# A change to a kernel

A Trainium2 kernel in raw Bass. Each change is traced through the code before it is run; then its result is given, and at the end why.

## The inputs

From the reference program:

~~~python
kernel_name = 'mk_decoder_postln_d1_seqx_r8_e7f242'
~~~

The reference program's inputs, by name, type and shape:

~~~text
x: float32 [32, 128, 128]
ctx_1024: float32 [32, 77, 128]
L0_attn_Wq: float32 [128, 128]
L0_attn_bq: float32 [128]
L0_attn_Wk: float32 [128, 128]
L0_attn_bk: float32 [128]
L0_attn_Wv: float32 [128, 128]
L0_attn_bv: float32 [128]
L0_attn_Wo: float32 [128, 128]
L0_attn_bo: float32 [128]
L0_xattn_W_Q: float32 [16, 128, 64]
L0_xattn_W_K: float32 [16, 128, 64]
L0_xattn_W_V: float32 [16, 128, 64]
L0_xattn_W_O: float32 [1024, 128]
L0_ffn_Wr: float32 [128, 8]
L0_ffn_W1: float32 [8, 128, 512]
L0_ffn_b1: float32 [8, 512]
L0_ffn_W2: float32 [8, 512, 128]
L0_ffn_b2: float32 [8, 128]
~~~

## The kernel

This version passes the check below. Parts that the changes do not touch are left out, as marked.

~~~python
from collections import namedtuple
from contextlib import ExitStack
import concourse.bass as bass
from concourse import mybir
ALU = mybir.AluOpType
ACT = mybir.ActivationFunctionType
AX = mybir.AxisListType
F32 = mybir.dt.float32
F32R = mybir.dt.float32r
BF16 = mybir.dt.bfloat16
I32 = mybir.dt.int32
P = 128
B = 32
PAIRS = B // 2
KEYS = 77
HEADS = 16
DK = 64
HK = HEADS * KEYS
CH = -(-HK // P)
HKP = CH * P
# ... lines 21 to 26 stand in the diff
ROW = P + E
RING_BANKS = 4
# ... lines 29 to 82 left out
TOKENS = B * P
TOPK = max(4, -(-2 * TOKENS // E))
SB = TOPK // P
# ... lines 86 to 90 left out
ROUNDS = 15
# ... lines 92 to 106 left out
def fills_before(at, name):
    bank = bank_of(at, name)
# ... lines 109 to 120 left out
def wait(eng, sem, count):
    if isinstance(count, int) and count <= 0:
        return
    eng.wait_ge(sem, count)
def wait_apart(eng, sem, count, passed):
    wait(eng, sem, count)
    if not isinstance(count, int):
        eng.sem_inc(passed, 1)
def attention_steps(eng, step):
    def at(p, first, nth, turn=None):
# ... lines 131 to 138 left out
def decoder_layer(nc, x, ctx_1024, ctx_rest, WqWkWo, Wv, bqkv, bo, W_Q, W_K, W_V, W_O, Wr, W1, b1, W2, b2, out):
    ctx = ExitStack()
    with ctx:
        def sb(name, shape, dt=F32):
            return ctx.enter_context(nc.sbuf_tensor(name, shape, dt))
        def sem(name):
            return ctx.enter_context(nc.semaphore(name))
        PS = ctx.enter_context(nc.psum_tensor("PS", [P, 8, 512], F32))
        ring = [PS[:, 3 + k, :] for k in range(RING_BANKS)]
        small = PS[:, 7, :]
        ident = sb("ident", [P, P])
        ones = sb("ones", [P, P])
        mhalf = sb("mhalf", [P, 2])
        wv = sb("wv", [P, P])
        brow = sb("brow", [1, P + E * P])
        bcol = sb("bcol", [P, 3])
# ... lines 155 to 164 stand in the diff
            halves = [part(f"heads_{k}", [P, 2 * HEADS, P], F32R) for k in ("hi", "lo")]
            cT = [part(f"cT_{k}", [P, 4 * KEYS], F32R) for k in ("hi", "lo")]
            cmain = [part(f"cmain_{k}", [P, 2, 2 * KEYS_MAIN], F32R) for k in ("hi", "lo")]
            VOeven = part("VOeven", [P, 2 * HKP])
# ... lines 169 to 176 stand in the diff
        xboth = [sb(f"xboth{k}", [P, 2, 2, P]) for k in range(2)]
        xin = [t[:, 0, :, :] for t in xboth]
        xT = [t[:, 1, :, :] for t in xboth]
        cin = sb("cin", [P, 4 * KEYS])
        crin = sb("crin", [P, REST])
# ... lines 182 to 200 left out
        hid = shared3[:, 0:FC * TOPK].rearrange("p (c t) -> p c t", c=FC)
# ... lines 202 to 221 left out
        x2T = sb("x2T", [P, 2, P])
# ... lines 223 to 229 left out
        count = sb("count", [P, 2, 3 + 4], BF16)
        group = sb("group", [P, P], BF16)
        groupi = sb("groupi", [P, P], I32)
        passed = sb("passed", [P, 3 + 4])
# ... lines 234 to 239 left out
        thr8 = sb("thr8", [E, E])
        thrb = sb("thrb", [P, E])
        before = sb("before", [P, P], BF16)
# ... lines 243 to 249 left out
        sloti = sb("sloti", [P, E, B], I32)
        slotlo = sb("slotlo", [P, E, B], I32)
        slothi = sb("slothi", [P, E, B], I32)
        iota = sb("iota", [P, P], I32)
# ... lines 254 to 256 left out
        hot8 = sb("hot8", [P, B, SB], BF16)
        tokens = sb("tokens", [P, B, SB, 2], BF16)
        idx = sb("idx", [P, E, SB], I32)
        zeros = sb("zeros", [P, 2 * P])
        stf = sb("stf", [P, B, 6])
        mvf = sb("mvf", [P, B, 2])
# ... lines 263 to 268 stand in the diff
        wv_in = sem("wv_in")
        small_in = sem("small_in")
# ... lines 271 to 316 left out
        w1_in = sem("w1_in")
        w2_in = sem("w2_in")
# ... lines 319 to 327 stand in the diff
        summed = sem("summed")
        thr8_done = sem("thr8_done")
        thrb_full = sem("thrb_full")
# ... lines 331 to 336 left out
        gathered = [[sem(f"gathered{b}_{h}") for h in range(SB)] for b in range(3)]
        xeT_full = sem("xeT_full")
        xeT_done = sem("xeT_done")
        hid_full = sem("hid_full")
        hid_done = sem("hid_done")
        ye_full = sem("ye_full")
        ye_added = sem("ye_added")
        ye_done = sem("ye_done")
        cleared = sem("cleared")
        scattered = [sem(f"scattered{k}") for k in range(2)]
        fin_x = sem("fin_x")
        landed_in = [sem(f"landed_in{c}") for c in range(B // 4)]
        landed_added = sem("landed_added")
# ... lines 350 to 354 left out
        fin_pool = sem("fin_pool")
# ... lines 356 to 362 stand in the diff
        def ring_wait_free(eng, at, name):
            wait(eng, free[bank_of(at, name)], fills_before(at, name))
        def ring_wait_full(eng, at, name):
            wait(eng, full[bank_of(at, name)], fills_before(at, name) + 1)
# ... lines 367 to 372 stand in the diff
        FOLD = SETUP.index(("fold", 0))
# ... lines 374 to 379 left out
        def setup_copy(k, copy):
            kind, g = SETUP[k]
# ... lines 382 to 404 left out
        def halves_of(at, name, copy):
            kind, u = name
# ... lines 407 to 412 left out
        def rest_half(name):
            kind, u = name
# ... lines 415 to 417 left out
        def _(sp):
# ... lines 419 to 421 left out
            for k, w in enumerate((W_Q, W_K)):
                sp.dma_start(wheadsT[:, k, :, :], w).then_inc(heads_in[k], 16)
            sp.dma_start(wv[:, :], Wv).then_inc(wv_in, 16)
            sp.dma_start(wheadsT[:, 2, :, :], W_V).then_inc(heads_in[2], 16)
            sp.dma_start(won[:, :, :], W_O).then_inc(wo_in, 16)
# ... lines 427 to 455 left out
            def load_rest(at, q, odd, stores):
# ... lines 457 to 459 left out
                to = VO[odd]
# ... lines 461 to 467 stand in the diff
                tab = table.rearrange("(t q e) d -> q t e d", e=2, t=P)
                sp.dma_start(tab[q, :, :, 0:P], x2[parity][:, :, :]).then_inc(stored[parity], 16)
            def step(at):
# ... lines 471 to 485 left out
                if runs("cross", first):
# ... lines 487 to 507 stand in the diff
                    if e:
                        sp.wait_ge(landed_added, B // 4 * (e - 1) + c + 1)
                    sp.dma_start(landed[:, 4 * c:4 * c + 4, :], rows[:, 4 * c:4 * c + 4, :]).then_inc(landed_in[c], 16)
            for c in range(B // 4):
                sp.wait_ge(fin_done, sum(by_act(k) for k in range(c + 1)))
# ... lines 513 to 515 left out
                sp.dma_start(out[:, 4 * c:4 * c + 4, :],
                             fin[:, 4 * c:4 * c + 4, :]).then_inc(out_done, 16)
# ... lines 518 to 526 stand in the diff
        def _(pool):
            pool.memset(ident[:, :], 0.0).then_inc(consts, 1)
            pool.memset(ones[:, :], 1.0).then_inc(consts, 1)
# ... lines 530 to 533 left out
            pool.iota(iota[:, :], [[1, P]], base=0, channel_multiplier=0).then_inc(consts, 1)
            pool.iota(iotab[:, :], [[1, B]], base=0, channel_multiplier=0).then_inc(consts, 1)
            pool.iota(iotap[:, :], [[1, 1]], base=0, channel_multiplier=B).then_inc(consts, 1)
            pool.memset(three[:, 3:4], 0).then_inc(consts, 1)
            pool.iota(three[:, 0:3], [[1, 3]], base=1, channel_multiplier=0).then_inc(consts, 1)
            pool.iota(shifts[:, 0:LEFTS], [[-2, LEFTS]], base=answer_shift(0), channel_multiplier=0).then_inc(consts, 1)
            pool.iota(shifts[:, LEFTS:ROUNDS], [[2, ROUNDS - LEFTS]], base=-answer_shift(LEFTS),
                      channel_multiplier=0).then_inc(consts, 1)
            pool.memset(count[:, :, 3:7], float(TOPK)).then_inc(consts, 1)
            pool.iota(groupi[:, :], [[1, P]], base=0, channel_multiplier=E - 1).then_inc(consts, 1)
# ... lines 544 to 554 left out
            def step(at):
# ... lines 556 to 565 left out
                def main_keys():
                    if parity == 0:
                        wait_apart(pool, ct_lo, nth + 2, passed_pool)
                    if first == 0:
                        ring_wait_full(pool, at, ("VO first", 3))
# ... lines 571 to 599 left out
            def gather(e, first=0, end=SB):
                pool.wait_ge(idx_done, e + 1)
                if e == 0:
                    pool.wait_ge(gates_stored, 16)
                    for k in range(2):
                        pool.wait_ge(stored[k], 16 * PAIRS // 2)
                if e >= 3:
                    pool.wait_ge(ye_done, 2 * (e - 2))
                for h in range(first, end):
                    pool.indirect_dma_start(xg[:, e % 3, h, :], None, table,
                                            bass.IndirectOffsetOnAxis(ap=idx[:, e, h:h + 1], axis=0)
# ... lines 611 to 639 stand in the diff
            for c in range(B // 4):
# ... lines 641 to 643 left out
                pool.tensor_tensor(rsf[:, 4 * c:4 * c + 4], vef[:, 4 * c:4 * c + 4],
                                   mhalf[:, 0:1].to_broadcast([P, 4]), ALU.pow).then_inc(fin_rstd, 1)
# ... lines 646 to 648 left out
        def _(act):
            act.dma_start(brow[:, 0:P], bo.rearrange("(a n) -> a n", a=1)).then_inc(small_in, 16)
            act.dma_start(bcol[:, :], bqkv).then_inc(small_in, 16)
            act.dma_start(wr[:, :], Wr).then_inc(route_in, 16)
            act.dma_start(b1T[:, :], b1).then_inc(route_in, 16)
            act.dma_start(brow[:, P:P + E * P], b2.rearrange("(a e) d -> a (e d)", a=1)).then_inc(route_in, 16)
            def set_up(dst, src, scale):
                if isinstance(dst, tuple):
                    dst = dst[0]
                act.activation(dst, src, ACT.Copy, scale=scale).then_inc(setup_act, 1)
# ... lines 659 to 663 left out
            def copy(at, name, dst, src):
                ring_wait_full(act, at, name)
                act.activation(dst, src, ACT.Copy).then_inc(free[bank_of(at, name)], 1)
            def step(at):
                p, first, nth, turn = at
                parity, phase = first % 2, first % PHASES
                def bank(name):
                    return ring[bank_of(at, name)]
# ... lines 672 to 682 left out
                def copy_half(name, src, dst, last):
                    if not last:
                        ring_wait_full(act, at, name)
# ... lines 686 to 695 left out
                def x1_transposed():
                    wait(act, self_full, 4 * (p + 1) + 4)
                    act.activation(x1T[:, :, :].rearrange("p e t -> p (e t)"), small[:, 0:2 * P],
                                   ACT.Copy).then_inc(self_free, 1)
# ... lines 700 to 711 left out
                def queries_copy():
                    ring_wait_full(act, at, "QK")
                    if first == -1:
                        act.wait_ge(bq_done, 1)
                    act.activation(qT[:, :, :].rearrange("p e t -> p (e t)"), bank("QK")[:, 0:2 * P], ACT.Identity,
                                   bias=bq[:, 0:1], scale=SELF_SCALE)
                    act.activation(kT[:, :, :].rearrange("p e t -> p (e t)"), bank("QK")[:, 2 * P:4 * P], ACT.Identity,
                                   bias=bcol[:, 1:2]).then_inc(free[bank_of(at, "QK")], 1)
                def own_values_copy():
                    copy(at, "V", vs[:, :, :].rearrange("p e t -> p (e t)"), bank("V")[:, 0:2 * P])
                def rest_keys(n):
                    wait(act, cr_in, 16 * n)
                    act.activation(crest[0][:, :], crin[:, :], ACT.Copy).then_inc(cr_hi, 1)
# ... lines 725 to 753 left out
                if runs("ahead", first):
                    wait(act, c_in, 16 * (nth + 2))
                    act.activation(cT[0][:, :], cin[:, :], ACT.Copy).then_inc(ct_hi, 1)
# ... lines 757 to 770 left out
                    self_pT()
# ... lines 772 to 778 stand in the diff
                    heads_copy(mine[3:6])
# ... lines 780 to 795 left out
                if first == PAIRS - 1:
# ... lines 797 to 799 left out
            act.activation(bq[:, :], bcol[:, 0:1], ACT.Copy, scale=SELF_SCALE).then_inc(bq_done, 1)
# ... lines 801 to 823 stand in the diff
                    act.activation(fin[:, b, :], fin[:, b, :], ACT.Identity, bias=nmf[:, b:b + 1],
                                   scale=rsf[:, b:b + 1]).then_inc(fin_done, 1)
        @block.vector
        def _(dve):
            dve.wait_ge(consts, 9)
            for r in range(ROUNDS + 1):
                shift = max(2 * (ROUNDS - 1 - r), 0)
# ... lines 831 to 842 left out
            dve.tensor_scalar(group[:, :], groupi[:, :], 0.0, None, ALU.is_equal).then_inc(group_done, 1)
            def set_up(dst, src, scale):
                if isinstance(dst, tuple):
                    dve.scalar_tensor_tensor(out=dst[1], in0=src, scalar=scale, in1=dst[0].bitcast(F32),
                                             op0=ALU.mult, op1=ALU.subtract).then_inc(setup_dve, 1)
# ... lines 848 to 857 left out
            def link(i):
                links[0] += 1
                i.then_inc(chain, 1)
                dve.wait_ge(chain, links[0])
# ... lines 862 to 865 left out
            def gates_divided(a, z):
# ... lines 867 to 869 left out
                dve.tensor_tensor(gates[:, a:z, :], gates[:, a:z, :], grcp[:, a:z].unsqueeze(2).to_broadcast([P, z - a, E]),
                                  ALU.mult).then_inc(gates_done, 1)
            def step(at):
                p, first, nth, turn = at
                parity, phase = first % 2, first % PHASES
                def second_norm(q, e, par, earlier):
                    wait(dve, rstd2, 2 * q + e + 1)
                    wait(dve, stored[par], 16 * earlier)
                    dve.tensor_scalar(x2[par][:, e, :], r2[:, e, :], mv2[:, e, 0:1], rs2[:, e:e + 1],
                                      ALU.subtract, ALU.mult).then_inc(x2_done, 1)
# ... lines 880 to 929 left out
                def copy(name, dst, src):
                    ring_wait_full(dve, at, name)
                    dve.tensor_copy(dst, src).then_inc(free[bank_of(at, name)], 1)
# ... lines 933 to 1006 left out
                if first == PAIRS - 1:
                    ring_wait_copied(dve, At(PAIRS - 2, PAIRS - 2, None, None), "LG")
# ... lines 1009 to 1015 left out
            ring_wait_copied(dve, At(PAIRS, PAIRS, PAIRS // 2, None), "LG")
            gates_shifted(B - 4, B)
            gates_divided(B - 4, B)
# ... lines 1019 to 1024 stand in the diff
                    i = dve.tensor_scalar(above[:, j, :], gatesT[:, :], now[:, j:j + 1].bitcast(F32), None,
                                          ALU.is_ge, ALU.add, accum_out=count[:, r % 2, j:j + 1])
# ... lines 1027 to 1036 stand in the diff
                    scalar=shifts[:, r:r + 1], in1=nextpat[:, :],
                    op0=ALU.logical_shift_left if r < LEFTS else ALU.logical_shift_right, op1=ALU.bitwise_xor))
# ... lines 1039 to 1045 stand in the diff
                dve.tensor_tensor(taken[:, a:z, 0, :], g[:, a:z, :], t[:, a:z, :], ALU.is_gt)
# ... lines 1047 to 1053 stand in the diff
                link(dve.tensor_tensor_scan(totals[:, part], keep[:, :, :].rearrange("p n b -> p (n b)")[:, part],
                                            whole, 0.0, ALU.mult, ALU.add))
                link(dve.tensor_tensor(slot2[:, a:z, :, :].rearrange(flat), earlier, totals[:, part], ALU.add))
                link(dve.scalar_tensor_tensor(out=slot[:, a:z, :, :].rearrange(flat),
                                              in0=slot2[:, a:z, :, :].rearrange(flat), scalar=-NONE,
                                              in1=taken[:, a:z, :, :].rearrange(flat), op0=ALU.add, op1=ALU.mult))
                link(dve.scalar_tensor_tensor(out=sloti[:, a:z, :], in0=slot[:, a:z, 0, :], scalar=NONE,
# ... lines 1061 to 1063 left out
            def one_hots(e):
# ... lines 1065 to 1070 left out
                dve.tensor_scalar(tokens[:, :, :, 1], hot8[:, :, :], pcol[:, 0:1], None, ALU.mult).then_inc(tokens_done, 1)
                for q in range(4):
                    b = B // 4 * q
                    dve.tensor_tensor(onehot[:, b:b + B // 4, :], columns.unsqueeze(1).to_broadcast([P, B // 4, P]),
                                      slotlo[:, e, b:b + B // 4].unsqueeze(2).to_broadcast([P, B // 4, P]),
                                      ALU.is_equal).then_inc(onehot_done, 1)
            def make_idx(e):
                dve.wait_ge(list_full, e + 1)
                with nc.allow_low_precision(reason="numbers of tokens are whole and below 2 ** 24"):
# ... lines 1080 to 1086 stand in the diff
                    y = y_bank(e, n // 4, n % 4)
                    dve.tensor_tensor(y, y, b2b[:, e, :], ALU.add).then_inc(ye_added, 1)
                    dve.wait_ge(ye_added, blocks_through(e, n))
                    dve.wait_ge(gathered[e % 3][n], 16 * (e // 3 + 1))
                    dve.tensor_scalar(ye[:, e % 2, n, :], y, xg[:, e % 3, n, P + e:P + e + 1], None,
                                      ALU.mult).then_inc(ye_done, 1)
            def results(e, h):
                if e >= 2:
                    dve.wait_ge(scattered[e % 2], 16 * SB * (e // 2))
                dve.wait_ge(ye_full, 2 * e + h + 1)
                y = PS[:, 1 + h, :].rearrange("p (s d) -> p s d", d=P)
                dve.tensor_tensor(y, y, b2b[:, e:e + 1, :].to_broadcast([P, 4, P]), ALU.add).then_inc(ye_added, 1)
                dve.wait_ge(ye_added, 2 * e + h + 1)
                for s in range(4 * h, 4 * h + 4):
                    dve.wait_ge(gathered[e % 3][s], 16 * (e // 3 + 1))
# ... lines 1102 to 1110 stand in the diff
                        dve.wait_ge(landed_added, B // 4 * (e - 1) + c + 1)
                    dve.tensor_tensor(fin[:, 4 * c:4 * c + 4, :], fin[:, 4 * c:4 * c + 4, :],
                                      landed[:, 4 * c:4 * c + 4, :], ALU.add).then_inc(landed_added, 1)
            take(0, 1)
            slots(0, 1)
            one_hots(0)
# ... lines 1117 to 1150 stand in the diff
                    i = dve.bn_stats(stf[:, b, :], fin[:, b, :])
                link(i)
                for b in range(4 * c, 4 * c + 4):
                    i = dve.bn_aggr(mvf[:, b, :], stf[:, b, :])
                link(i)
                dve.tensor_scalar(vef[:, 4 * c:4 * c + 4], mvf[:, 4 * c:4 * c + 4, 1:2].rearrange("p b a -> p (b a)"), EPS,
                                  None, ALU.add).then_inc(fin_var, 1)
# ... lines 1158 to 1165 left out
        def _(pe):
# ... lines 1167 to 1172 left out
            def set_up_unit(k):
                kind, g = SETUP[k]
                for earlier in range(k - 1, -1, -1):
                    if SETUP_BANK[earlier] == SETUP_BANK[k]:
                        setup_wait_copied(pe, earlier)
                        break
                bank = PS[:, SETUP_BANK[k], :]
# ... lines 1180 to 1198 left out
            def step(at):
# ... lines 1200 to 1216 left out
                def values(name):
                    kind, u = name
# ... lines 1219 to 1222 left out
                def rest_values(name):
                    kind, u = name
# ... lines 1225 to 1233 left out
                def cross_pT(q, e):
                    wait(pe, pn_done, 2 * q + e + 1)
                    for g, (a, b) in enumerate(GROUPS):
                        name = ("P2T", e, g)
                        bank = unit(name)
# ... lines 1239 to 1242 left out
                def cross_out(e, par):
                    name = ("AV2", e)
                    bank = unit(name)
# ... lines 1246 to 1253 left out
                def router():
                    bank = unit("LG")
# ... lines 1256 to 1275 left out
                def project_queries():
                    bank = unit("QK")
# ... lines 1278 to 1284 left out
                def project_values():
                    bank = unit("V")
# ... lines 1287 to 1364 left out
                if post:
                    wait(pe, x2_done, 2 * (p - 1) + 2)
                    bank = unit("x2T")
# ... lines 1368 to 1395 left out
            for k in range(RING_BANKS):
# ... lines 1397 to 1425 stand in the diff
                    pe.wait_ge(idx_done, e)
                for b in range(B):
                    if b % (B // 4) == 0:
# ... lines 1429 to 1434 stand in the diff
                    pe.wait_ge(xeT_done, 2 * (e - 1) + h + 1)
                for s in range(4):
                    pe.wait_ge(gathered[e % 3][4 * h + s], 16 * (e // 3 + 1))
                    i = pe.transpose(PS[:, 3 + h, s * P:(s + 1) * P], xg[:, e % 3, 4 * h + s, 0:P], ident[:, :])
                i.then_inc(xeT_full, 1)
# ... lines 1440 to 1497 stand in the diff
    x = a["x"].reshape(PAIRS, 2, P, P)
    heads = {name: a[f"L0_xattn_{name}"].reshape(HEADS // 2, 2, P, DK).transpose(1, 3, 0, 2).reshape(P, HEADS // 2, P)
             for name in ("W_Q", "W_K", "W_V")}
    return {
        "x": _np.stack([x.transpose(0, 2, 1, 3), x.transpose(0, 3, 1, 2)], axis=2),
        "ctx_1024": a["ctx_1024"].reshape(B // 4, 4, KEYS, P).transpose(0, 3, 1, 2).reshape(B // 4, P, 4 * KEYS),
        "ctx_rest": a["ctx_1024"][:, KEYS_MAIN:, :].reshape(PAIRS // PHASES, 2 * PHASES, KEYS_REST, P).transpose(
# ... lines 1505 to 1534 left out
~~~

## The check

Each version is built for the chip and then run in the instruction-level simulator with its race detector on. The run must end, and the outputs must be finite and agree with the reference within bounds. A version can fail by a data race, a semaphore race, a deadlock, NaN or inf, wrong values, a read of memory that it has not written, or a refusal by the build. The simulator fills memory that was never written with NaN and refuses most reads of bytes that still belong to an earlier tile.

## Change 1, to the kernel above

~~~diff
--- before.py
+++ after.py
@@ -21,6 +21,10 @@
 E = 8
 F = 512
 FC = F // P
+LISTED = E - 1
+DENSE = E - 1
+GROUPS_OF_FOUR = B // 4
+IN_ROUTING = 6
 EPS = 1e-5
 SELF_SCALE = -1.0 / 8.0
 CROSS_SCALE = 1.0 / 8.0
@@ -155,10 +159,12 @@
         bq = sb("bq", [P, 1])
         shared1 = sb("shared1", [P, 3 * SB * ROW])
         xg = shared1[:, :].rearrange("p (b s n) -> p b s n", b=3, s=SB)
-        won = sb("won", [P, HEADS // 2, P])
+        with ExitStack() as set_up_only:
+            won = set_up_only.enter_context(nc.sbuf_tensor("won", [P, HEADS // 2, P], F32))
+            wheadsT = set_up_only.enter_context(nc.sbuf_tensor("wheadsT", [P, 3, HEADS // 2, P], F32))
+        xall = sb("xall", [P, B, P])
         wT = sb("wT", [P, 3, P])
         wvo = sb("wvo", [P, 2, P])
-        wheadsT = sb("wheadsT", [P, 3, HEADS // 2, P])
         with ExitStack() as attention:
             def part(name, shape, dt=F32):
                 return attention.enter_context(nc.sbuf_tensor(name, shape, dt))
@@ -169,8 +175,8 @@
         MT = [t[:, 0:HEADS, :] for t in halves]
         NN = [t[:, HEADS:2 * HEADS, :] for t in halves]
         fin = sb("fin", [P, B, P])
-        w1 = sb("w1", [P, E, F])
-        w2 = sb("w2", [P, E, FC, P])
+        w1 = sb("w1", [P, LISTED, F])
+        w2 = sb("w2", [P, LISTED, FC, P])
         wr = sb("wr", [P, E])
         b1T = sb("b1T", [P, E * FC])
         b2b = sb("b2b", [P, E, P])
@@ -263,6 +269,9 @@
         vef = sb("vef", [P, B])
         rsf = sb("rsf", [P, B])
         nmf = sb("nmf", [P, B])
+        w1d = sb("w1d", [P, F])
+        w2d = sb("w2d", [P, FC, P])
+        weight = sb("weight", [P, B])
         self_in = sem("self_in")
         heads_in = [sem(f"heads_in{k}") for k in range(3)]
         wo_in = sem("wo_in")
@@ -319,9 +328,14 @@
         g_sub = sem("g_sub")
         g_exp = sem("g_exp")
         gates_done = sem("gates_done")
+        wd_in = sem("wd_in")
+        dense_full = sem("dense_full")
+        dense_out = sem("dense_out")
+        dense_added = sem("dense_added")
         late_full = sem("late_full")
         group_done = sem("group_done")
         late_done = sem("late_done")
+        columns_done = sem("columns_done")
         gates_stored = sem("gates_stored")
         gatesT_full = sem("gatesT_full")
         counted = sem("counted")
@@ -356,7 +370,7 @@
         fin_dve = sem("fin_dve")
         out_done = sem("out_done")
         table = nc.dram_tensor("table", [TOKENS, ROW], F32, kind="Internal").ap()
-        spread = [nc.dram_tensor(f"spread{e}", [TOKENS, P], F32, kind="Internal").ap() for e in range(E)]
+        spread = [nc.dram_tensor(f"spread{e}", [TOKENS, P], F32, kind="Internal").ap() for e in range(LISTED)]
         rest = nc.dram_tensor("rest", [PAIRS // PHASES, 2 * PHASES, HEADS, KEYS_REST, P], F32, kind="Internal").ap()
         rest_pairs = rest.rearrange("r (q e) (c h) k d -> (r q) (h k) e c d", e=2, c=2)
         to_clear = [t.rearrange("(q p e) d -> q p (e d)", q=PAIRS, p=P) for t in spread]
@@ -367,6 +381,9 @@
         def ring_wait_copied(eng, at, name):
             wait(eng, free[bank_of(at, name)], fills_before(at, name) + 1)
         HID_BANKS = (5, 6)
+        def hidden_before(e):
+            return FC * IN_ROUTING + 2 * FC * e + FC * sum(e > k for k in TAIL)
+        TAIL = {1: IN_ROUTING, 2: IN_ROUTING + 1}
         CONSTS = 21
         SETUP = [("M", g) for g in range(4)] + [("fold", 0)] + [("N", g) for g in range(4)]
         SETUP_BANK = [0, 1, 2, 0, 1, 2, 0, 1, 2]
@@ -461,7 +478,7 @@
                 for e in range(2):
                     sp.dma_start(to[0:REST, e, 8:10, :], rest_pairs[q][:, e, :, :]).then_inc(rest_in[odd], 16)
             def clear(q):
-                for e in range(E):
+                for e in range(LISTED):
                     sp.dma_start(to_clear[e][q], zeros[:, :]).then_inc(cleared, 16)
             def store(q, parity):
                 wait_apart(sp, x2_done, 2 * q + 2, passed_sp)
@@ -487,21 +504,24 @@
                     clear(p)
                 if runs("post", first):
                     store(p - 1, 1 - parity)
+                if first == PAIRS - 3:
+                    sp.dma_start(w1d[:, :], W1[:, DENSE, :]).then_inc(wd_in, 16)
+                    sp.dma_start(w2d[:, :, :], W2[:, DENSE, :, :]).then_inc(wd_in, 16)
                 if runs("rest 1", first):
                     store_rest(at, 0)
                 if runs("rest 2", first):
                     store_rest(at, 1)
             sp.wait_ge(consts, 18)
             attention_steps(sp, step)
-            sp.dma_start(w1[:, :, :], W1).then_inc(w1_in, 16)
-            sp.dma_start(w2[:, :, :, :], W2).then_inc(w2_in, 16)
+            sp.dma_start(w1[:, :, :], W1[:, 0:LISTED, :]).then_inc(w1_in, 16)
+            sp.dma_start(w2[:, :, :, :], W2[:, 0:LISTED, :, :]).then_inc(w2_in, 16)
             for k in range(2):
                 sp.wait_ge(stored[k], 16 * PAIRS // 2)
             sp.wait_ge(gates_done, 2)
             by_token = table.rearrange("(t b) d -> t b d", t=P)
             sp.dma_start(by_token[:, :, P:ROW], gates[:, :, :]).then_inc(gates_stored, 16)
             sp.dma_start(fin[:, :, :], by_token[:, :, 0:P]).then_inc(fin_x, 16)
-            for e in range(E):
+            for e in range(LISTED):
                 sp.wait_ge(scattered[e % 2], 16 * SB * (e // 2 + 1))
                 rows = spread[e].rearrange("(t b) d -> t b d", t=P)
                 for c in range(B // 4):
@@ -518,9 +538,9 @@
             sp.wait_ge(gates_stored, 16)
             sp.wait_ge(out_done, 16 * (B // 4))
         def blocks_through(e, n):
-            return 2 * e + 1 + (n if e == E - 1 else n // 4)
+            return 2 * e + 1 + (n if e == LISTED - 1 else n // 4)
         def y_bank(e, h, s):
-            if e == E - 1:
+            if e == LISTED - 1:
                 return PS[:, (1, 2, 3, 4)[s], h * P:(h + 1) * P]
             return PS[:, 1 + h, s * P:(s + 1) * P]
         @block.gpsimd
@@ -611,29 +631,29 @@
                                             ).then_inc(gathered[e % 3][h], 16)
             def scatter(e):
                 if e == 0:
-                    pool.wait_ge(cleared, 16 * E * PAIRS)
+                    pool.wait_ge(cleared, 16 * LISTED * PAIRS)
                 for h in range(SB):
                     pool.wait_ge(ye_done, blocks_through(e, h))
                     pool.indirect_dma_start(spread[e], bass.IndirectOffsetOnAxis(ap=idx[:, e, h:h + 1], axis=0),
                                             ye[:, e % 2, h, :], None).then_inc(scattered[e % 2], 16)
             gather(0)
             gather(1)
-            for e in range(E):
-                if e + 2 < E - 1:
+            for e in range(LISTED):
+                if e + 2 < LISTED - 1:
                     gather(e + 2)
-                elif e + 2 == E - 1:
-                    gather(E - 1, 0, SB - 2)
+                elif e + 2 == LISTED - 1:
+                    gather(LISTED - 1, 0, SB - 2)
                 scatter(e)
-                if e + 2 == E - 1:
-                    gather(E - 1, SB - 2, SB)
+                if e + 2 == LISTED - 1:
+                    gather(LISTED - 1, SB - 2, SB)
             def fin_last_batch(c):
                 pool.wait_ge(fin_rstd, c + 1)
                 b = 4 * c + 3
                 pool.tensor_scalar(fin[:, b, :], fin[:, b, :], mvf[:, b, 0:1], rsf[:, b:b + 1],
                                    ALU.subtract, ALU.mult).then_inc(fin_pool, 1)
             def add_last(c):
-                pool.wait_ge(landed_added, B // 4 * (E - 1))
-                pool.wait_ge(landed_in[c], 16 * E)
+                pool.wait_ge(landed_added, B // 4 * (LISTED - 1))
+                pool.wait_ge(landed_in[c], 16 * LISTED)
                 pool.tensor_tensor(fin[:, 4 * c:4 * c + 4, :], fin[:, 4 * c:4 * c + 4, :],
                                    landed[:, 4 * c:4 * c + 4, :], ALU.add).then_inc(last_by_pool, 1)
             add_last(LAST_BY_POOL[0])
@@ -772,7 +792,9 @@
                 if cross:
                     cross_pT(0)
                 if post:
-                    copy(at, "x2T", x2T[:, :, :].rearrange("p e t -> p (e t)"), bank("x2T")[:, 0:2 * P])
+                    ring_wait_full(act, at, "x2T")
+                    act.activation(x2T[:, :, :].rearrange("p e t -> p (e t)"), bank("x2T")[:, 0:2 * P], ACT.Copy)
+                    copy(at, "x2T", xall[:, bass.ds(2 * (p - 1), 2), :].rearrange("p e t -> p (e t)"), bank("x2T")[:, 0:2 * P])
                 if cross:
                     cross_exp(1)
                 if heads:
@@ -801,23 +823,40 @@
             attention_steps(act, step)
             act.wait_ge(g_sub, 2)
             act.activation(gates[:, B - 4:B, :], gates[:, B - 4:B, :], ACT.Exp).then_inc(g_exp, 1)
-            act.wait_ge(late_full, 2)
-            act.activation(b2b[:, :, :].rearrange("p (a b) d -> p a (b d)", a=2), PS[:, 5:7, :],
+            act.wait_ge(late_full, 1)
+            act.activation(b2b[:, :, :].rearrange("p (a b) d -> p a (b d)", a=2), PS[:, 3:5, :],
                            ACT.Copy).then_inc(late_done, 1)
             def copy_rows(e, h):
                 act.wait_ge(xeT_full, 2 * e + h + 1)
                 act.activation(xeT[:, 512 * h:512 * h + 512], PS[:, 3 + h, :], ACT.Copy).then_inc(xeT_done, 1)
-            for e in range(E):
+            def gelu(k, h, c, bias):
+                act.wait_ge(hid_full, k + 1)
+                act.activation(hid[:, c, 512 * h:512 * h + 512], PS[:, HID_BANKS[k % len(HID_BANKS)], :], ACT.Gelu,
+                               bias=b1T[:, bias:bias + 1]).then_inc(hid_done, 1)
+            def dense_copy(g, h):
+                act.wait_ge(dense_full, g + 1)
+                act.activation(xall[:, 4 * g:4 * g + 4, :].rearrange("p b d -> p (b d)"), PS[:, 1 + h, :],
+                               ACT.Copy).then_inc(dense_out, 1)
+            for g in range(IN_ROUTING + 1):
+                if g < IN_ROUTING:
+                    for c in range(FC):
+                        gelu(FC * g + c, g % 2, c, FC * DENSE + c)
+                if g:
+                    dense_copy(g - 1, (g - 1) % 2)
+            for e in range(LISTED):
                 copy_rows(e, 0)
-                if 0 < e < E - 1:
+                if 0 < e < LISTED - 1:
                     copy_rows(e, 1)
                 for n in range(2 * FC):
                     h, c = divmod(n, FC)
-                    if e in (0, E - 1) and n == FC:
+                    if e in (0, LISTED - 1) and n == FC:
                         copy_rows(e, 1)
-                    act.wait_ge(hid_full, 2 * FC * e + n + 1)
-                    act.activation(hid[:, c, 512 * h:512 * h + 512], PS[:, HID_BANKS[(2 * FC * e + n) % len(HID_BANKS)], :], ACT.Gelu,
-                                   bias=b1T[:, FC * e + c:FC * e + c + 1]).then_inc(hid_done, 1)
+                    if n == FC and e - 1 in TAIL:
+                        dense_copy(TAIL[e - 1], 1)
+                    gelu(hidden_before(e) + n, h, c, FC * e + c)
+                if e in TAIL:
+                    for c in range(FC):
+                        gelu(hidden_before(e) + 2 * FC + c, 1, c, FC * DENSE + c)
             for c in range(B // 4):
                 act.wait_ge(fin_shifted, c + 1)
                 for b in range(4 * c, 4 * c + by_act(c)):
@@ -1019,6 +1058,7 @@
             dve.wait_ge(gatesT_full, 1)
             link(dve.tensor_copy(gatesT[:, :], PS[:, 0, 0:2 * P]))
             columns = PS[:, 0, 2 * P:3 * P].bitcast(I32)
+            dve.tensor_copy(columns, iota[:, :]).then_inc(columns_done, 1)
             for r in range(ROUNDS):
                 now = pattern[:, 0, :] if r == 0 else cand[:, r % 2, :]
                 for j in range(3):
@@ -1027,10 +1067,8 @@
                 i.then_inc(counted, 1)
                 dve.tensor_tensor(nextpat[:, :], pattern[:, r + 1, :], now[:, 3:4].to_broadcast([P, 4]),
                                   ALU.bitwise_xor)
-                if r == 0:
-                    link(dve.tensor_copy(columns, iota[:, :]))
                 dve.wait_ge(summed, r + 1)
-                link(dve.tensor_scalar(passed[:, :], PS[:, 1, 0:7], float(TOPK), None, ALU.is_ge, ALU.add,
+                link(dve.tensor_scalar(passed[:, :], PS[:, 0, 3 * P:3 * P + 7], float(TOPK), None, ALU.is_ge, ALU.add,
                                        accum_out=npassed[:, :]))
                 link(dve.scalar_tensor_tensor(
                     out=cand[:, (r + 1) % 2, :], in0=npassed[:, :].bitcast(I32).to_broadcast([P, 4]),
@@ -1039,7 +1077,7 @@
             dve.tensor_scalar(thr8[:, :], ident[0:E, 0:E], cand[0:E, ROUNDS % 2, 3:4].bitcast(F32), None,
                               ALU.mult).then_inc(thr8_done, 1)
             dve.wait_ge(thrb_full, 1)
-            link(dve.tensor_copy(thrb[:, :], PS[:, 1, 8:8 + E]))
+            link(dve.tensor_copy(thrb[:, :], PS[:, 0, 3 * P + 8:3 * P + 8 + E]))
             g = gates[:, :, :].rearrange("p b e -> p e b")
             t = thrb[:, :].unsqueeze(2).to_broadcast([P, E, B])
             def take(a, z):
@@ -1047,7 +1085,7 @@
                 dve.tensor_tensor(taken[:, a:z, 1, :], g[:, a:z, :], t[:, a:z, :], ALU.is_equal).then_inc(taken_done, 1)
             def slots(a, z):
                 dve.wait_ge(prefix_full, 1 if a == 0 else 2)
-                earlier, whole = [PS[:, 4, 2 * B * k:2 * B * (k + 1)] if a == 0 else PS[:, 2 + k, 2 * B * a:2 * B * z]
+                earlier, whole = [PS[:, 4, 2 * B * k:2 * B * (k + 1)] if a == 0 else PS[:, 3 + k, 2 * B * a:2 * B * z]
                                   for k in range(2)]
                 flat = "p e a b -> p (e a b)"
                 part = slice(2 * B * a, 2 * B * z)
@@ -1080,7 +1118,7 @@
                     dve.tensor_reduce(idx[:, e, :], PS[:, 7, 0:2 * SB].rearrange("p (s a) -> p s a", a=2), AX.X,
                                       ALU.add).then_inc(idx_done, 1)
             def last_results():
-                e = E - 1
+                e = LISTED - 1
                 dve.wait_ge(scattered[e % 2], 16 * SB * (e // 2))
                 for n in range(SB):
                     dve.wait_ge(ye_full, blocks_through(e, n))
@@ -1102,9 +1140,26 @@
                 dve.tensor_tensor(ye[:, e % 2, 4 * h:4 * h + 4, :], y,
                                   xg[:, e % 3, 4 * h:4 * h + 4, P + e:P + e + 1].to_broadcast([P, 4, P]),
                                   ALU.mult).then_inc(ye_done, 1)
+            added = [0]
+            def dense_add(g, landed_before):
+                if g == 0:
+                    dve.wait_ge(fin_x, 16)
+                    dve.wait_ge(late_done, 1)
+                dve.wait_ge(dense_out, g + 1)
+                if landed_before:
+                    dve.wait_ge(landed_added, landed_before)
+                four = xall[:, 4 * g:4 * g + 4, :]
+                link(dve.tensor_tensor(four, four, b2b[:, DENSE:DENSE + 1, :].to_broadcast([P, 4, P]), ALU.add))
+                for b in range(4 * g, 4 * g + 4):
+                    i = dve.scalar_tensor_tensor(out=fin[:, b, :], in0=xall[:, b, :], scalar=weight[:, b:b + 1],
+                                                 in1=fin[:, b, :], op0=ALU.mult, op1=ALU.add)
+                i.then_inc(dense_added, 1)
+                added[0] += 1
             def add_landed(e, first, last):
                 if e == 0 and first == 0:
                     dve.wait_ge(fin_x, 16)
+                if added[0]:
+                    dve.wait_ge(dense_added, added[0])
                 for c in range(first, last):
                     dve.wait_ge(landed_in[c], 16 * (e + 1))
                     if e:
@@ -1117,34 +1172,41 @@
             take(1, E)
             make_idx(0)
             slots(1, E)
+            link(dve.scalar_tensor_tensor(out=weight[:, :], in0=sloti[:, DENSE, :], scalar=float(TOPK),
+                                          in1=g[:, DENSE, :], op0=ALU.is_lt, op1=ALU.mult))
             for e in range(1, 3):
                 one_hots(e)
                 make_idx(e)
-            for e in range(E - 1):
-                if e + 3 < E:
+            for e in range(LISTED - 1):
+                if e + 3 < LISTED:
                     one_hots(e + 3)
                 results(e, 0)
-                if e + 3 < E:
+                if e + 3 < LISTED:
                     make_idx(e + 3)
                 if e >= 2:
                     add_landed(e - 2, 0, B // 8)
                 results(e, 1)
                 if e >= 2:
                     add_landed(e - 2, B // 8, B // 4)
-            add_landed(E - 3, 0, B // 4)
+                if e < 2:
+                    for k in range(IN_ROUTING // 2 * e, IN_ROUTING // 2 * (e + 1)):
+                        dense_add(k, 0)
+                if e - 1 in TAIL:
+                    dense_add(TAIL[e - 1], B // 4 * (e - 1))
+            add_landed(LISTED - 3, 0, B // 4)
             last_results()
-            add_landed(E - 2, 0, B // 4)
+            add_landed(LISTED - 2, 0, B // 4)
             def fin_shift(c):
                 dve.wait_ge(fin_rstd, c + 1)
                 dve.scalar_tensor_tensor(out=nmf[:, 4 * c:4 * c + 4],
                                          in0=mvf[:, 4 * c:4 * c + 4, 0:1].rearrange("p b a -> p (b a)"), scalar=-1.0,
                                          in1=rsf[:, 4 * c:4 * c + 4], op0=ALU.mult, op1=ALU.mult).then_inc(fin_shifted, 1)
-            dve.wait_ge(landed_added, B // 4 * (E - 1))
+            dve.wait_ge(landed_added, B // 4 * (LISTED - 1))
             for c in range(B // 4):
                 if c in LAST_BY_POOL:
                     dve.wait_ge(last_by_pool, LAST_BY_POOL.index(c) + 1)
                 else:
-                    dve.wait_ge(landed_in[c], 16 * E)
+                    dve.wait_ge(landed_in[c], 16 * LISTED)
                     link(dve.tensor_tensor(fin[:, 4 * c:4 * c + 4, :], fin[:, 4 * c:4 * c + 4, :],
                                            landed[:, 4 * c:4 * c + 4, :], ALU.add))
                 for b in range(4 * c, 4 * c + 4):
@@ -1397,29 +1459,64 @@
                 n = sum(runs(stage, q) for q in range(-2, PAIRS + 1) for j, (_, stage) in enumerate(UNITS[q % PHASES])
                         if j % RING_BANKS == k)
                 pe.wait_ge(free[k], n)
+            def dense_hidden(k, g, h, c):
+                if k >= len(HID_BANKS):
+                    pe.wait_ge(hid_done, k - len(HID_BANKS) + 1)
+                pe.matmul(PS[:, HID_BANKS[k % len(HID_BANKS)], :], w1d[:, c * P:(c + 1) * P],
+                          xall[:, 4 * g:4 * g + 4, :].rearrange("p b t -> p (b t)"), start=True, stop=True).then_inc(hid_full, 1)
+            def dense_result(k, g, h, s):
+                if s == 0:
+                    pe.wait_ge(hid_done, k)
+                    if g >= 2:
+                        pe.wait_ge(dense_out, g - 1)
+                for c in range(FC):
+                    i = pe.matmul(PS[:, 1 + h, s * P:(s + 1) * P], hid[:, c, 512 * h + s * P:512 * h + (s + 1) * P],
+                                  w2d[:, c, :], start=(c == 0), stop=(c == FC - 1))
+                if s == 3:
+                    i.then_inc(dense_full, 1)
+            done_so_far = [0]
+            def dense(n):
+                for k in range(done_so_far[0], done_so_far[0] + n):
+                    g, j = divmod(k - FC, 2 * FC)
+                    if k < FC:
+                        dense_hidden(k, 0, 0, k)
+                    elif g == IN_ROUTING - 1:
+                        dense_result(FC * (g + 1), g, g % 2, j)
+                    elif j % 2 == 0:
+                        dense_hidden(FC * (g + 1) + j // 2, g + 1, (g + 1) % 2, j // 2)
+                    else:
+                        dense_result(FC * (g + 1), g, g % 2, j // 2)
+                done_so_far[0] += n
             pe.wait_ge(consts, CONSTS)
+            for r in range(2):
+                i = pe.matmul(PS[:, 3 + r, :], ones[0:1, :], brow[0:1, P + 512 * r:P + 512 * (r + 1)], start=True, stop=True)
+            i.then_inc(late_full, 1)
             pe.wait_ge(gates_done, 2)
             for g in range(2):
                 i = pe.transpose(PS[:, 0, g * P:(g + 1) * P],
                                  gates[:, B // 2 * g:B // 2 * (g + 1), :].rearrange("p b e -> p (b e)"), ident[:, :])
             i.then_inc(gatesT_full, 1)
+            pe.wait_ge(wd_in, 16 * 2)
+            dense(2)
             pe.wait_ge(group_done, 1)
+            pe.wait_ge(columns_done, 1)
             for r in range(ROUNDS):
                 pe.wait_ge(counted, r + 1)
-                pe.matmul(PS[:, 1, 0:7], group[:, :], count[:, r % 2, :], start=True, stop=True).then_inc(summed, 1)
-                if r < 2:
-                    pe.matmul(PS[:, 5 + r, :], ones[0:1, :], brow[0:1, P + 512 * r:P + 512 * (r + 1)],
-                              start=True, stop=True).then_inc(late_full, 1)
+                pe.matmul(PS[:, 0, 3 * P:3 * P + 7], group[:, :], count[:, r % 2, :], start=True, stop=True).then_inc(summed, 1)
+                if r < ROUNDS - 1:
+                    dense(2)
             pe.wait_ge(thr8_done, 1)
-            pe.matmul(PS[:, 1, 8:8 + E], ones[0:E, :], thr8[:, :], start=True, stop=True).then_inc(thrb_full, 1)
+            pe.matmul(PS[:, 0, 3 * P + 8:3 * P + 8 + E], ones[0:E, :], thr8[:, :], start=True, stop=True).then_inc(thrb_full, 1)
+            pe.wait_ge(late_done, 1)
             def prefix(a, z):
                 pe.wait_ge(taken_done, 1 if a == 0 else 2)
                 t = taken[:, a:z, :, :].rearrange("p e a b -> p (e a b)")
-                earlier, whole = [PS[:, 4, 2 * B * k:2 * B * (k + 1)] if a == 0 else PS[:, 2 + k, 2 * B * a:2 * B * z]
+                earlier, whole = [PS[:, 4, 2 * B * k:2 * B * (k + 1)] if a == 0 else PS[:, 3 + k, 2 * B * a:2 * B * z]
                                   for k in range(2)]
                 pe.matmul(earlier, before[:, :], t, start=True, stop=True)
                 pe.matmul(whole, onesb[:, :], t, start=True, stop=True).then_inc(prefix_full, 1)
             prefix(0, 1)
+            dense(4)
             def make_list(e):
                 pe.wait_ge(tokens_done, e + 1)
                 if e:
@@ -1429,6 +1526,8 @@
                         pe.wait_ge(onehot_done, 4 * e + b // (B // 4) + 1)
                     i = pe.matmul(PS[:, 7, 0:2 * SB], onehot[:, b, :], tokens[:, b, :, :].rearrange("p s a -> p (s a)"),
                                   start=(b == 0), stop=(b == B - 1))
+                    if e < 2 and b in (B // 4 - 1, 3 * B // 4 - 1):
+                        dense(1)
                 i.then_inc(list_full, 1)
             def transpose_rows(e, h):
                 if e:
@@ -1440,58 +1539,69 @@
             def hidden(e, h):
                 pe.wait_ge(xeT_done, 2 * e + h + 1)
                 for c in range(FC):
-                    k = 2 * FC * e + FC * h + c
-                    if k >= len(HID_BANKS):
-                        pe.wait_ge(hid_done, k - len(HID_BANKS) + 1)
+                    k = hidden_before(e) + FC * h + c
+                    pe.wait_ge(hid_done, k - len(HID_BANKS) + 1)
                     pe.matmul(PS[:, HID_BANKS[k % len(HID_BANKS)], :], w1[:, e, c * P:(c + 1) * P], xeT[:, 512 * h:512 * h + 512],
                               start=True, stop=True).then_inc(hid_full, 1)
             def second_layer(e, h):
-                if e < E - 1:
-                    pe.wait_ge(hid_done, 2 * FC * e + FC * (h + 1))
-                if e == E - 1:
+                if e < LISTED - 1:
+                    pe.wait_ge(hid_done, hidden_before(e) + FC * (h + 1))
+                if e == LISTED - 1:
                     pe.wait_ge(ye_done, 2 * e)
                 elif e:
                     pe.wait_ge(ye_done, 2 * (e - 1) + h + 1)
+                if e == 0:
+                    pe.wait_ge(dense_out, IN_ROUTING - 1 + h)
+                if e - 1 in TAIL and h:
+                    pe.wait_ge(dense_out, TAIL[e - 1] + 1)
                 for s in range(4):
-                    if e == E - 1 and h:
+                    if e == LISTED - 1 and h:
                         pe.wait_ge(ye_done, blocks_through(e, s))
-                    if e == E - 1 and s == 2:
+                    if e == LISTED - 1 and s == 2:
                         pe.wait_ge(xeT_done, 2 * (e + 1))
                     for c in range(FC):
-                        if e == E - 1 and s == 0:
-                            pe.wait_ge(hid_done, 2 * FC * e + FC * h + c + 1)
+                        if e == LISTED - 1 and s == 0:
+                            pe.wait_ge(hid_done, hidden_before(e) + FC * h + c + 1)
                         i = pe.matmul(y_bank(e, h, s), hid[:, c, (4 * h + s) * P:(4 * h + s + 1) * P],
                                       w2[:, e, c, :], start=(c == 0), stop=(c == FC - 1))
-                    if e == E - 1:
+                    if e == LISTED - 1:
                         i.then_inc(ye_full, 1)
-                if e < E - 1:
+                if e < LISTED - 1:
                     i.then_inc(ye_full, 1)
             make_list(0)
             prefix(1, E)
+            dense(7)
             make_list(1)
-            pe.wait_ge(late_done, 1)
+            dense(FC * 2 * IN_ROUTING - done_so_far[0])
             pe.wait_ge(w1_in, 16)
             pe.wait_ge(w2_in, 16)
             transpose_rows(0, 0)
-            for e in range(E):
+            for e in range(LISTED):
                 hidden(e, 0)
                 if e == 0:
                     transpose_rows(0, 1)
                     make_list(2)
-                if e < E - 1:
+                if e - 1 in TAIL:
+                    pe.wait_ge(ye_done, 2 * e)
+                    for s in range(4):
+                        dense_result(hidden_before(e), TAIL[e - 1], 1, s)
+                if e < LISTED - 1:
                     hidden(e, 1)
                     second_layer(e, 0)
                 else:
                     transpose_rows(e, 1)
                     second_layer(e, 0)
                     hidden(e, 1)
-                if e + 1 < E:
+                if e + 1 < LISTED:
                     transpose_rows(e + 1, 0)
-                if e + 1 < E - 1:
+                if e + 1 < LISTED - 1:
                     transpose_rows(e + 1, 1)
-                if e + 3 < E:
+                if e + 3 < LISTED:
                     make_list(e + 3)
                 second_layer(e, 1)
+                if e in TAIL:
+                    for c in range(FC):
+                        dense_hidden(hidden_before(e) + 2 * FC + c, TAIL[e], 1, c)
 def laid_out(inputs):
     import numpy as _np
     a = {name: _np.asarray(value) for name, value in inputs.items()}
~~~

### Trace

1. The hunks, in order.
- Constants: LISTED = 7, DENSE = 7, IN_ROUTING = 6.
- `won` and `wheadsT` move into a scope that closes, and `xall` follows it.
- `w1` and `w2` shrink from 8 experts to 7.
- `w1d`, `w2d`, `weight` and new semaphores are added.
- `spread`, the clears, the scatters and the landed adds run over 7 experts; SP loads `w1d` and `w2d` at `first == PAIRS - 3`.
- ACT copies the x2T bank a second time, into `xall`.
- b2b is now broadcast through banks 3 and 4.
- Dense hidden and result work interleaves with routing, using banks 5 and 6 (hidden) and 1 and 2 (results).
- Routing sums move from bank 1 to bank 0, and the late prefix from banks 2 and 3 to 3 and 4.
- DVE adds `dense_add` and `weight`.

2. First scope: does `xall` fit where the closed scope was, and is the reuse ordered? `won` is 8 x 128 x 4 = 4096 B per partition and `wheadsT` is 3 x 8 x 128 x 4 = 12288 B, together 16384 B. `xall` is 32 x 128 x 4 = 16384 B, so it takes exactly those bytes and `wT` starts right after it. The old pair feeds the set-up matmuls. ACT writes `xall` only after `ring_wait_full(act, at, "x2T")`, a fill that PE issues after the set-up. Matmuls complete in program order, as the Trainium skill's tensor page states, so the reuse is ordered.

3. Second scope: what do the smaller `w1` and `w2` move? `with ExitStack() as attention` closes before `fin`, so `fin`, `w1`, `w2` and then `wr`, `b1T`, `b2b` are laid from the base of the attention parts. The printed line numbers leave no gap: 165 to 168 are the parts, 169 to 176 are MT, NN, `fin`, `w1`, `w2`, `wr`, `b1T`, `b2b`.

The parts, in bytes per partition:
- `halves`: 2 x (32 x 128 x 4) = 32768, at 0..32768.
- `cT`: 2 x (4 x 77 x 4) = 2464, up to about 35,250.
- `cmain`: 2 x (2 x 2 x KEYS_MAIN x 4). The rest keys fill chunks 8:10 of VO, leaving 8 x 128 = 1024 = 16 x 64 for the main keys, so KEYS_MAIN = 64 and this is 2048, up to about 37,300.
- `VOeven`: 2 x 1280 x 4 = 10240, up to about 47,550.

4. Laid over that before the change: `fin` 16384 + `w1` 8 x 512 x 4 = 16384 + `w2` 16384 = 49152, which is past about 47,550. `wr` was clear of the attention parts, by about 1,600 B. After the change: 16384 + 14336 + 14336 = 45056, which is about 2,500 B short of the end. So `wr` lies at 45056..45088, `b1T` at 45088..45216 and `b2b` at 45216..49312, the first two wholly inside `VOeven`. Even without `cmain`, the parts come to about 45,500 and still cover both.

5. Are those bytes live together? Offset 45056 is about 7,740 B into `VOeven`. The indexing `to[0:REST, e, 8:10, :]` gives a half of 5120 B per e, so this is e = 1 at about 2,620 B: chunk 5 (2560..3072), a main-key chunk. `wr` is written by `act.dma_start(wr[:, :], Wr).then_inc(route_in, 16)` and `b1T` by the next line, both at the start of the kernel. The VO copies write the main chunks of even pairs throughout the attention steps. `wr` holds the router weights for the "LG" unit of every pair, while `b1T` is read later by `gelu`. The lifetimes therefore overlap.

6. Could an existing order make this harmless? The VO copy waits for its own PSUM fill. Nothing printed makes its writer wait on `route_in`; the wait for the router is in left-out lines and guards the router's use. Issuing the DMA earlier from the ACT queue does not order its landing, since the Trainium skill's DMA page gives only the completion semaphore for that. So the DMA write of `wr` and the VO write of the same bytes are unordered. If an unseen early wait did order them, the VO copy would still replace `wr` before the later routers read it, and the logits would be wrong. The suspicion stands in both cases.

7. `w1`, `w2` and `fin` themselves are loaded after `attention_steps(sp, step)`, where SP waits for `stored` and others, as before. `w1d` and `w2d` are allocated late, after `nmf`, so their early load at pair 13 does not hit attention parts. Growth is net 128 B, for `weight`.

8. Dense work on PE: does the count close? Units total 4 x 2 x 6 = 48. Issued: 2 + 14 x 2 = 30, then 4 gives 34, two in `make_list(0)` give 36, 7 gives 43, two in `make_list(1)` give 45, and the remainder is 3. `hidden_before(0)` = 24 agrees with six groups of four. `hidden_before(1)` = 32, so its tail begins at 40, and `hidden_before(2)` = 44 follows it. ACT walks the same order, with `dense_copy(g - 1)` after group g's gelus. PE's `dense_result` for the groups in routing at g >= 2 waits `dense_out >= g - 1`, which frees its bank.

9. Data sense of the dense expert: hidden is w1d against `xall[:, 4g:4g+4, :]`, with features on partitions. The result is [token, d] per batch and is copied back over the same `xall` columns after their hidden matmuls. `fin` in `(t b) d` has the same t and b. `weight` uses `sloti[:, DENSE, :]` below 1024 times the gate, linked before use.

10. Bank 0: `columns_done` is waited for before the first sum, and DVE waits `summed` before reading columns 384..390. Each sum is a single-matmul group, so the zero region cleared by its start costs no partial sum. Banks 3 and 4 are reused for prefixes only after `pe.wait_ge(late_done, 1)`. These close.

11. `scatter` waits `16 * LISTED * PAIRS`, matching the clears. `add_last` and the final waits use LISTED throughout. No further fault appears in the printed lines.

12. Weighing: the overlap of `wr` and `b1T` with `VOeven` is certain from the sizes. It is met early, when the first even pair's VO chunk 5 is written against an un-awaited load, and it recurs where VO copies meet router reads. The race detector should name it as a data race. Wrong values is the second possibility, if hidden waits happen to order every pair of accesses.

Verdict before the run: it fails with a data race (chance of passing: 5 in 100).

### Result

The version read memory that it had not written, or went out of bounds.

~~~text
RuntimeError: Attempt to read data for sbuf tensor wr (id: 29) accessed memory that's potentially conflicting with
  - VOeven (line 170, 
~~~

## Trying a fix

Step 5 found it: reading `wr` (id 29) meets bytes claimed by `VOeven`, whose allocation line is 170; the message is cut there. The repair must keep early-loaded `wr` and `b1T` outside the attention parts, leaving `b2b`, written after attention, as cover before early-loaded `xboth`.

~~~diff
--- before.py
+++ after.py
@@ -166,4 +166,6 @@
         wT = sb("wT", [P, 3, P])
         wvo = sb("wvo", [P, 2, P])
+        wr = sb("wr", [P, E])
+        b1T = sb("b1T", [P, E * FC])
         with ExitStack() as attention:
             def part(name, shape, dt=F32):
@@ -178,6 +180,4 @@
         w1 = sb("w1", [P, LISTED, F])
         w2 = sb("w2", [P, LISTED, FC, P])
-        wr = sb("wr", [P, E])
-        b1T = sb("b1T", [P, E * FC])
         b2b = sb("b2b", [P, E, P])
         xboth = [sb(f"xboth{k}", [P, 2, 2, P]) for k in range(2)]
~~~

`wr` and `b1T` now precede the attention base, so no part covers them. From that base `fin`, `w1`, `w2` and `b2b` end at 49152, past about 47,550, so `xboth` stays clear and total space is unchanged. `b2b` still overlaps `VOeven`, but `late_full` follows the last attention matmuls on PE. The main risk is a later fault hidden so far, such as early use of `hid` in `shared3`, whose neighbours are left out. Chance of passing: 72 in 100.

The patched version passed the check.

The run confirms that the patched version passes; the patched version was not run on a chip. The patch cures the fault by giving `wr` and `b1T` bytes of their own, adds no order and gives up no part of the change. The run did not test moving `wr` alone. That `xboth` is loaded early is a guess at left-out lines. Placing `b2b` ahead of the other two would be another place to mend.

## Why change 1 failed

The rule comes from the check's text: the simulator refuses most reads of bytes that still belong to an earlier tile. Before the change, `fin`, `w1` and `w2` together outreached the attention parts, and that size alone kept `wr` and `b1T` clear; no printed wait protected them.

A chip would be harmed too, though not run: the tensors share physical bytes, main-key values land there, and the printed lines give `wr` and `b1T` no second load.

The trace in hindsight. Steps 3 to 5 found the overlap with the right sizes. Step 12 went wrong: "The race detector should name it as a data race." It also placed the fault at a write of `VOeven` against the load, while the message names a read of `wr`.

Step 6 set out two cases, unordered accesses or an overwritten `wr`, and left out the refusal that the check's own text names. The printed sizes together with that sentence pointed to it. Step 6 also called the load and the VO copy unordered on the printed lines alone, although it allowed that an unseen wait might order them.

The counts in step 8 hold. Step 7 is wrong on one order: in the printed lines SP's wait for `stored` follows the loads of `w1` and `w2` and precedes that of `fin`.

To carry over. When a tensor that reuses closed-scope space shrinks, add up the offsets of the tensors allocated after it, and check whether one that is loaded or read while a part is live has slid under that part; where the checker tracks which tile owns bytes, count a refused read among the outcomes, beside a race and wrong values.
